# A change to a kernel

A Trainium2 kernel in raw Bass. Each change is traced through the code before it is run; then its result is given, and at the end why.

## The inputs

From the reference program:

~~~python
kernel_name = 'mk_flamingo_gated_d1_seqx_r2_573eb0'
~~~

The reference program's inputs, by name, type and shape:

~~~text
x: float32 [16, 512, 1024]
ctx_2048: float32 [16, 512, 1024]
g_xattn: float32 [1]
g_ffn: float32 [1]
L0_xattn_ssm_kernel: float32 [64, 1024]
L0_xattn_D: float32 [64]
L0_ffn_gate_w: float32 [1024, 7]
L0_ffn_expert_bias: float32 [7]
L0_ffn_shared_w1: float32 [1, 1024, 1024]
L0_ffn_shared_w2: float32 [1, 512, 1024]
L0_ffn_routed_w1: float32 [7, 1024, 1024]
L0_ffn_routed_w2: float32 [7, 512, 1024]
~~~

## The kernel

This version passes the check below. Parts that the changes do not touch are left out, as marked.

~~~python
import math
import numpy as np
import concourse.bass as bass
from concourse import mybir
from collections import namedtuple
from contextlib import ExitStack
F32 = mybir.dt.float32
F32R = mybir.dt.float32r
I32 = mybir.dt.int32
ALU = mybir.AluOpType
ACT = mybir.ActivationFunctionType
AX = mybir.AxisListType
P = 128
BANK = 512
HD = 8
PAIRS = HD * (HD + 1) // 2
EPS = 1e-5
LN = slice(0, 2)
# ... lines 19 to 24 stand in the diff
    def sb(self, name, shape, dt=F32):
        return self.ctx.enter_context(self.nc.sbuf_tensor(f"{self.tag}_{name}", shape, dt))
    def ps(self, name, shape, dt=F32):
        return self.ctx.enter_context(self.nc.psum_tensor(f"{self.tag}_{name}", shape, dt))
    def sem(self, name):
        return self.ctx.enter_context(self.nc.semaphore(f"{self.tag}_{name}"))
# ... lines 31 to 35 left out
def prepare_filters(nc, ssm_kernel, D, filt_hi, filt_lo, z_d, out):
    H, L = ssm_kernel.shape
    T = z_d.shape[0] - P
    BACK = 2 * P
    FROM = 3 * P
    with ExitStack() as ctx:
# ... lines 42 to 47 left out
        zero = m.sb("zero", [P, L])
        cleared, loaded, tapped, summed, rounded, split, zeroed, stored = (
            m.sem(n) for n in ("cleared", "loaded", "tapped", "summed", "rounded", "split", "zeroed", "stored"))
# ... lines 51 to 65 left out
        def _(dve):
# ... lines 67 to 77 left out
            nc.vector.tensor_tensor(lo[:, TAPS:PAD], both[:, :], hi[:, TAPS:PAD].bitcast(F32),
                                    ALU.subtract).then_inc(split, 1)
# ... lines 80 to 85 stand in the diff
    G = NT // 2
    E = gate_w.shape[1]
    NB = B // 2
    D1 = HD // 2 - 1
    RUN = HD * (D1 + 1)
    QX = HD + D1
    M = G * B
    HALF = L // 2
    GQ = 32
# ... lines 95 to 99 left out
    TW = 6 * P
# ... lines 101 to 107 left out
    def blocks(a):
        if a < G:
            return [("T", a - c, c) for c in range(a + 1)]
        near = [("T", a - c, c) for c in range(G, a + 1)]
        if a < G + 2:
            return [("S", a + 2 - c, c) for c in (2, 3)] + near
# ... lines 114 to 134 stand in the diff
        z = m.sb("z", [P, L])
        zT = m.sb("zT", [P, NT, P])
        ident = m.sb("ident", [P, P])
        gate_s = m.sb("gate_s", [P, NT, GQ])
# ... lines 139 to 142 left out
        tg = m.sb("tg", [P, 1])
        eps = m.sb("eps", [P, 1])
        minus_half = m.sb("minus_half", [P, 1])
        logit = m.sb("logit", [P, H, E])
        stats = m.sb("stats", [P, 2, 6])
        mv = m.sb("mv", [P, 2])
        sums = m.sb("sums", [P, 2])
# ... lines 150 to 156 stand in the diff
        psL = m.ps("psL", [P, BANK])
        const = m.sem("const")
        made = m.sem("made")
        gate = m.sem("gate")
# ... lines 161 to 165 left out
        x1_out, z_out, zT_out, l_out = m.sem("x1_out"), m.sem("z_out"), m.sem("zT_out"), m.sem("l_out")
        kx_set = m.sem("kx_set")
        kv_set = m.sem("kv_set")
        sq_set = m.sem("sq_set")
        hi_set, minus_set, lo_in = m.sem("hi_set"), m.sem("minus_set"), [m.sem(f"lo_in{k}") for k in range(2)]
        u_set, u_hi_set, u_lo_set = m.sem("u_set"), m.sem("u_hi_set"), m.sem("u_lo_set")
        v_done, v_set = m.sem("v_done"), m.sem("v_set")
        y_done, y_set = m.sem("y_done"), m.sem("y_set")
# ... lines 174 to 177 left out
        multiplied, added = m.sem("multiplied"), m.sem("added")
# ... lines 179 to 181 left out
        z_turned, zT_set = m.sem("z_turned"), m.sem("zT_set")
# ... lines 183 to 188 stand in the diff
        def keys_of(half):
            return slice((1 - half) * G, (2 - half) * G)
        def runs(t, half, offset, *dims):
            a = t[:, half * G:(half + 1) * G]
            return bass.AP(a.tensor, a.offset + offset, [a.ap[0], [QX, M], *dims])
        def wait(eng, sem, value):
            if not (isinstance(value, int) and value <= 0):
                eng.wait_ge(sem, value)
# ... lines 197 to 208 left out
        def _(sp):
# ... lines 210 to 232 left out
                sp.dma_start(z_rows[h], z[:, :]).then_inc(z_out, 16)
# ... lines 234 to 239 stand in the diff
            load_keys(1)
            load_sums(0)
            def step(h, u, ahead, back, back2):
                if back2:
# ... lines 244 to 251 stand in the diff
                    store_x1(h - 1)
# ... lines 253 to 262 stand in the diff
            sp.dma_start(logit_d, logit[:, :, :]).then_inc(l_out, 16)
            sp.wait_ge(zT_out, 16 * H)
# ... lines 265 to 323 left out
        def _(act):
# ... lines 325 to 392 left out
            def normal_x1(h):
                act.wait_ge(rooted[1], ROOT * h + ROOT)
                nc.scalar.activation(z[:, :], x1[:, :], ACT.Identity, bias=root[1][:, 1:2],
                                     scale=root[1][:, 0:1]).then_inc(z_set, 1)
            def columns(h, half):
                act.wait_ge(z_turned, 2 * h + half + 1)
                if half == 0:
                    wait(act, zT_out, 16 * h)
                    wait(act, parts_done, h)
                nc.scalar.activation(zT[:, half * G:(half + 1) * G, :].rearrange("p t n -> p (t n)"), psZ[:, :],
                                     ACT.Copy).then_inc(zT_set, 1)
            def gate_parts(h):
# ... lines 405 to 410 stand in the diff
            squares(0, 1)
# ... lines 412 to 418 left out
            def step(h, u, ahead, back, back2):
# ... lines 420 to 426 left out
                if ahead:
                    high(h + 1, 1 - u, 0)
                if back2:
                    columns(h - 2, 0)
# ... lines 431 to 436 stand in the diff
                if back2:
                    columns(h - 2, 1)
# ... lines 439 to 460 stand in the diff
                if ahead:
                    high_u(h + 1)
# ... lines 463 to 476 stand in the diff
                dve.wait_ge(x_in[u], uses(h, u))
                wait(dve, rooted[0], ROOT * h)
                for half in range(2):
                    nc.vector.bn_stats(stats[:, half, :], xn[u][:, half * HALF:(half + 1) * HALF]).then_inc(told, 1)
                dve.wait_ge(told, 3 * h + 2)
                dve.sem_inc(passed, 1)
                nc.vector.bn_aggr(mv[:, :], stats[:, :, :].rearrange("p a b -> p (a b)")).then_inc(told, 1)
            def differences(h):
                dve.wait_ge(kv_set, 2 * h + 1)
                dve.wait_ge(sq_set, 2 * h + 1)
# ... lines 487 to 504 left out
                def place(first, *dims):
                    return bass.AP(base.tensor, base.offset + first, [base.ap[0], [HD * HD, M], *dims])
# ... lines 507 to 524 left out
            def residual(h, u, half):
                cols = slice(half * HALF, (half + 1) * HALF)
                dve.wait_ge(o_turned, 2 * h + half + 1)
                if half == 0:
                    dve.wait_ge(x_in[u], uses(h, u))
                    wait(dve, x1_out, 16 * h)
                    wait(dve, z_set, h)
                    wait(dve, centered, h)
                nc.vector.scalar_tensor_tensor(out=x1[:, cols], in0=psO[:, :], scalar=tg[:, 0:1], in1=xn[u][:, cols],
                                               op0=ALU.mult, op1=ALU.add,
                                               accum_out=sums[:, half:half + 1]).then_inc(x1_set, 1)
            def logits(h):
                dve.wait_ge(l_done, h + 1)
                nc.vector.tensor_tensor(logit[:, h, :], psL[:, L_AT:L_AT + E], bias[:, :], ALU.add).then_inc(l_set, 1)
            def pairs(h, half):
                dve.wait_ge(kx_set, 2 * h + 2)
                wait(dve, lo_in[half], 16 * h)
                tiles = keys_of(half).start // G
                dst = kv[half][:, :, :, :].rearrange("p t b i -> p (t b) i")
                nc.vector.tensor_tensor(dst[:, :, HD:RUN].rearrange("p m (d i) -> p m d i", i=HD),
                                        runs(kx, tiles, 0, [0, D1], [1, HD]), runs(kx, tiles, 1, [1, D1], [1, HD]),
# ... lines 546 to 551 stand in the diff
            dve.wait_ge(made, 2)
            dve.sem_inc(passed, 1)
# ... lines 554 to 557 left out
            dve.wait_ge(gate, 1)
            dve.wait_ge(const, 48)
            def step(h, u, ahead, back, back2):
# ... lines 561 to 563 left out
                if back:
                    residual(h - 1, 1 - u, 0)
                    multiply(h - 1, 1 - u, 1)
# ... lines 567 to 574 stand in the diff
                if ahead:
                    differences(h + 1)
                add_up(h, 0)
# ... lines 578 to 589 stand in the diff
                cols = slice(d * P, (d + 1) * P)
                nc.tensor.matmul(acc, w_hi[:, cols], x_hi, start=start, stop=False, skip_group_check=True)
                nc.tensor.matmul(acc, w_hi[:, cols], x_lo, start=False, stop=False, skip_group_check=True)
                return nc.tensor.matmul(acc, w_lo[:, cols], x_hi, start=False, stop=stop, skip_group_check=True)
            def half_of(t, tile, half):
                return t[:, tile, half * NB:(half + 1) * NB, :].rearrange("p b i -> p (b i)")
            def conv(h, u, n, between=None):
# ... lines 597 to 604 left out
                parts = [terms[:2], terms[2:]] if n in (G, NT - 1) else [terms]
                for part in parts:
                    for half in range(2):
                        acc = psY[n % 2][:, half, 0:NB * PAIRS]
# ... lines 609 to 626 left out
            def shared(h, u, k):
                if k == 0:
                    pe.wait_ge(u_hi_set, h + 1)
                    pe.wait_ge(u_lo_set, h + 1)
                pe.wait_ge(y_set, NT * h + 3 + 2 * k)
                for half in range(2):
                    acc = psY[0][:, half, 0:NB * PAIRS]
                    for c in range(2):
                        last = thrice(acc, tz_hi[u], tz_lo[u], G + k - c, half_of(u_hi, 1 - c, half),
                                      half_of(u_lo, 1 - c, half), c == 0, c == 1)
                    last.then_inc(v_done, 1)
# ... lines 638 to 644 left out
            def turn_o(h, half):
                pe.wait_ge(added, 3 * (2 * h + half + 1))
                wait(pe, x1_set, 2 * h + half)
                for t in range(G):
                    last = nc.tensor.transpose(psO[:, t * P:(t + 1) * P], oT[half][:, t, :], ident[:, :])
                last.then_inc(o_turned, 1)
            def turn_z(h, half):
                pe.wait_ge(z_set, h + 1)
                wait(pe, zT_set, 2 * h + half)
                for t in range(G):
                    cols = slice(half * HALF + t * P, half * HALF + (t + 1) * P)
                    last = nc.tensor.transpose(psZ[:, t * P:(t + 1) * P], z[:, cols], ident[:, :])
                last.then_inc(z_turned, 1)
# ... lines 658 to 672 left out
            def step(h, u, ahead, back, back2):
# ... lines 674 to 694 left out
                conv(h, u, 5, turnings)
# ... lines 696 to 711 stand in the diff
            capacity, slots, H):
    D, F2 = shared_w1.shape[1:]
    F = F2 // 2
    E = routed_w1.shape[0]
    C, FC = D // P, F // P
    PARTS = (4, 3, 3)
    PER = sum(PARTS)
# ... lines 719 to 725 stand in the diff
    T = B * H * HD
    S = H * HD
    BITS = 30
    assert slots == PER * M and M <= P and HALF <= BANK and H % (2 * GT) == 0 and GT * P <= BANK
    assert PER % 2 == 0 and E % 2 == 1 and E >= 5 and E * H <= BANK
    o_half = [out[0:T, b * HALF:(b + 1) * HALF].rearrange("(b h j) l -> h b j l", b=B, j=HD) for b in range(2)]
    list_of = [list_d, nc.dram_tensor("list_e", (E * slots + P, 2), I32).ap()]
# ... lines 733 to 754 stand in the diff
        lists = [m.sb(f"lists{n}", [M, TILES, 2]) for n in range(2)]
        tokens = m.sb("tokens", [M, TILES], I32)
        nobody = m.sb("nobody", [M, TILES])
        scale = m.sb("scale", [M, TILES])
        stage_i = [m.sb(f"stage_i{n}", [P, 1], I32) for n in range(2)]
# ... lines 760 to 770 stand in the diff
        thr = m.sb("thr", [P, E], I32)
        cand = m.sb("cand", [P, E], I32)
        bit = m.sb("bit", [P, E], I32)
# ... lines 774 to 783 stand in the diff
            at = [0]
            def piece(*shape):
                n = int(np.prod(shape))
# ... lines 787 to 792 left out
        logit, beat, itok, iexp = early[0](H, E), early[0](E, H), early[0](H), early[0](E)
# ... lines 794 to 804 left out
        first, second, none, gap, weight = (late(H) for _ in range(5))
        psC = psT[:, 0, 0:E]
        psR = psT[:, 1, 0:E * H]
        const = m.sem("const")
        made = m.sem("made")
        gate = m.sem("gate")
        passed = m.sem("passed")
        logit_in = m.sem("logit_in")
        numbered = m.sem("numbered")
        negexp = m.sem("negexp")
# ... lines 815 to 819 left out
        w1_in = [m.sem(f"w1_in{j}") for j in range(FC)]
        w2_in = m.sem("w2_in")
        w1h_set, w1l_set = m.sem("w1h_set"), m.sem("w1l_set")
        w2h_set, w2l_set = m.sem("w2h_set"), m.sem("w2l_set")
        z_in = [m.sem(f"z_in{t}") for t in range(2)]
        z_got = [m.sem(f"z_got{t}") for t in range(2)]
        z_turned = m.sem("z_turned")
        zh_set, zl_set = m.sem("zh_set"), m.sem("zl_set")
        up_gate, up = m.sem("up_gate"), m.sem("up")
# ... lines 829 to 832 left out
        y_set = m.sem("y_set")
# ... lines 834 to 847 left out
        def wait(eng, sem, value):
            if not (isinstance(value, int) and value <= 0):
                eng.wait_ge(sem, value)
# ... lines 851 to 856 left out
        PLACES = [["scores"]] + [STEPS[a:a + EACH] for a in range(0, len(STEPS), EACH)] + [[]]
        LEAD = len(PLACES)
        assert LEAD == 9 and GS >= LEAD + 3 and (GS - 1 - LEAD) % 2 == 0
        def shared(k):
            return Grp("shared", k, GT * k, 0, GT, k % 2 if isinstance(k, int) else None, 0, k if isinstance(k, int) else 2)
# ... lines 862 to 906 left out
        def block_cols(j, b):
            return slice(b * F + j * P, b * F + (j + 1) * P)
        @block.sync
        def _(sp):
            def load_pair(n, j, src):
                if j < 2:
                    wait(sp, w2h_set, FC * n)
                    wait(sp, w2l_set, FC * n)
                else:
                    sp.wait_ge(w1h_set, 2 * FC * n + 2 * (j - 1))
                    sp.wait_ge(w1l_set, 2 * FC * n + 2 * (j - 1))
                for b in range(2):
                    sp.dma_start(raw1[j % 2][:, :, b, :],
                                 src[:, block_cols(j, b)].rearrange("(c p) f -> p c f", p=P)).then_inc(w1_in[j], 16)
# ... lines 921 to 924 left out
            def load_z(k, t):
                wait(sp, zh_set, GT * k + (t - 1))
                wait(sp, zl_set, GT * k + (t - 1))
                sp.dma_start(zin[t % 2][:, :], zT_d[GT * k + t].rearrange("p c n -> p (c n)")).then_inc(z_in[t % 2], 16)
            def half_of(t, half):
                return y[t % 2][:, half * HALF:(half + 1) * HALF]
            def residual(k, t, half):
                wait(sp, stored[t % 2][half], 16 * (GT // 2 * k + t // 2))
                sp.dma_start(half_of(t, half), o_half[half][GT * k + t]).then_inc(res_in[t % 2][half], 16)
# ... lines 934 to 945 left out
            def last_rows(k, ahead):
# ... lines 947 to 951 left out
                if ahead:
                    residual(k + 1, 0, 1)
                store(k, 3, 1)
# ... lines 955 to 972 stand in the diff
            load_w2(0, shared_w2[0])
            sp.wait_ge(rdone, SCORE_STEPS)
            for t in range(2):
                for half in range(2):
                    residual(0, t, half)
            load_z(1, 2)
            load_z(1, 3)
            load_z(2, 0)
            load_z(2, 1)
            def shared_rows(k):
                load_z(k + 1, 2)
                load_z(k + 1, 3)
# ... lines 985 to 1015 left out
        def _(pool):
# ... lines 1017 to 1091 left out
            one = expert_groups(1, 0)
# ... lines 1093 to 1099 left out
            two = expert_groups(2, 0)
# ... lines 1101 to 1104 left out
            last = expert_groups(E, 0)
            around(last, expert_groups(E - 1, 0)[-1], [None, None])
            for t in range(PARTS[-1]):
                scatter(last[-1], t)
        @block.scalar
        def _(act):
# ... lines 1111 to 1118 stand in the diff
                    if grp.kind == "routed":
                        act.wait_ge(down, 2 * (grp.tile - PARTS[0]))
                nc.scalar.activation(w2h[:, c, :], raw2[:, c, :], ACT.Copy).then_inc(w2h_set, 1)
            def split(grp, t):
                w = width(grp)
                cols = slice(t * w, (t + 1) * w)
                if grp.kind == "shared":
                    act.wait_ge(z_in[slot_at(grp, t)], 16 * round_at(grp, t) + 16)
                    nc.scalar.activation(zh[:, :, cols], zin[slot_at(grp, t)][:, :].rearrange("p (c n) -> p c n", c=C),
                                         ACT.Copy).then_inc(zh_set, 1)
                else:
                    act.wait_ge(z_turned, PER * (grp.n - 1) + (grp.at + t + 1))
                    nc.scalar.activation(zh[:, :, cols].rearrange("p (b c) n -> p b c n", b=2),
                                         psT[:, :, 0:C // 2 * w].rearrange("p b (c n) -> p b c n", n=w),
                                         ACT.Copy).then_inc(zh_set, 1)
            def swish(grp, j):
                w = width(grp) * grp.nt
                act.wait_ge(up_gate, FC * grp.k + (j + 1))
                wait(act, gated, FC * grp.k + j)
                nc.scalar.activation(act_s[:, 0:w], ps1[j % 2][:, 1, 0:w], ACT.Silu).then_inc(silu, 1)
            def high(grp, j):
# ... lines 1140 to 1145 stand in the diff
                    if cur.i == 1 and j == 0:
# ... lines 1147 to 1152 stand in the diff
                        split(nxt, t)
                        if turnover(cur, nxt) and t == 1:
                            w1_high(nxt.n, 0)
# ... lines 1156 to 1173 stand in the diff
            v = nc.vector
            done = [0]
# ... lines 1176 to 1254 left out
            def route(step):
# ... lines 1256 to 1301 left out
                elif step == "no first":
                    link(v.tensor_scalar(none, first, BIG, None, ALU.is_equal))
                    replace(first, 0)
                    dve.sem_inc(routed, 1)
# ... lines 1306 to 1313 stand in the diff
                nc.vector.tensor_tensor(w2l[:, c, :], raw2[:, c, :], w2h[:, c, :].bitcast(F32),
                                        ALU.subtract).then_inc(w2l_set, 1)
            def split(grp, t):
                w = width(grp)
                cols = slice(t * w, (t + 1) * w)
                dve.wait_ge(zh_set, grp.tile + (t + 1))
                if grp.kind == "shared":
                    nc.vector.tensor_tensor(zl[:, :, cols], zin[slot_at(grp, t)][:, :].rearrange("p (c n) -> p c n", c=C),
                                            zh[:, :, cols].bitcast(F32), ALU.subtract).then_inc(zl_set, 1)
                else:
                    nc.vector.tensor_tensor(zl[:, :, cols].rearrange("p (b c) n -> p b c n", b=2),
                                            psT[:, :, 0:C // 2 * w].rearrange("p b (c n) -> p b c n", n=w),
                                            zh[:, :, cols].rearrange("p (b c) n -> p b c n", b=2).bitcast(F32),
                                            ALU.subtract).then_inc(zl_set, 1)
# ... lines 1328 to 1338 left out
            def result(grp, t, half):
                s = slot_at(grp, t)
                dve.wait_ge(down, 2 * (grp.tile + t) + (half + 1))
                cols = slice(half * HALF, (half + 1) * HALF)
# ... lines 1343 to 1346 left out
                else:
                    r = PER * (grp.n - 1) + (grp.at + t)
                    dve.wait_ge(y_free[s], round_at(grp, t) + 1)
                    nc.vector.tensor_scalar(y[s][0:M, cols], ps2[0:M, half, 0:HALF], scale[:, bass.ds(r, 1)],
                                            None, ALU.mult).then_inc(y_set, 1)
            def weights_listed():
                dve.wait_ge(merged, 2)
                nc.vector.tensor_scalar(scale[:, :], scale[:, :], tg[0:M, 0:1], None, ALU.mult).then_inc(scaled, 1)
                dve.wait_ge(scaled, 1)
            def group(prev, cur, nxt):
                places = PLACES[cur.k] if cur.kind == "shared" and isinstance(cur.k, int) and cur.k < LEAD else []
                for j in range(FC):
                    gate_up(cur, j)
                    low(cur, j)
# ... lines 1361 to 1368 stand in the diff
                for what, t, half in window(prev, nxt):
                    if what == "tile":
                        split(nxt, t)
                        if turning and t == 1:
                            w1_low(nxt.n, 0)
                        if turning and t == nxt.nt - 1:
# ... lines 1375 to 1391 stand in the diff
                    result(expert_groups(E, 0)[-1], t, half)
        @block.tensor
        def _(pe):
            def turn(grp, t):
# ... lines 1396 to 1398 left out
                if not (isinstance(r, int) and r == 0):
                    pe.wait_ge(zh_set, grp.tile + t)
                    pe.wait_ge(zl_set, grp.tile + t)
                for c in range(C):
                    cc = c % (C // 2)
                    last = nc.tensor.transpose(psT[:, c // (C // 2), cc * M:(cc + 1) * M],
                                               zin[s][0:M, c * P:(c + 1) * P], ident[0:M, 0:M])
                last.then_inc(z_turned, 1)
            def first_product(grp, j, b):
# ... lines 1408 to 1418 stand in the diff
                if t == 0 and half == 0:
# ... lines 1420 to 1424 left out
                rows = slice(t * w, (t + 1) * w)
                wait(pe, y_set, 2 * (grp.tile + t) + (half - 1))
                acc = ps2[0:w, half, 0:HALF]
                cols = slice(half * HALF, (half + 1) * HALF)
                for f in range(FC):
                    nc.tensor.matmul(acc, hh[grp.u][:, f, rows], w2h[:, f, cols], start=(f == 0), stop=False)
                    nc.tensor.matmul(acc, hh[grp.u][:, f, rows], w2l[:, f, cols], start=False, stop=False)
                    last = nc.tensor.matmul(acc, hl[grp.u][:, f, rows], w2h[:, f, cols],
# ... lines 1433 to 1455 left out
            def group(prev, cur, nxt):
                places = PLACES[cur.k] if cur.kind == "shared" and isinstance(cur.k, int) and cur.k < LEAD else []
                pe.wait_ge(zh_set, cur.tile + cur.nt)
                pe.wait_ge(zl_set, cur.tile + cur.nt)
                left = list(places)
                for j in range(FC):
                    if cur.i == 0:
                        pe.wait_ge(w1h_set, 2 * FC * cur.n + 2 * (j + 1))
# ... lines 1464 to 1470 stand in the diff
                    if what == "tile":
# ... lines 1472 to 1478 left out
            last = expert_groups(E, 0)[-1]
# ... lines 1480 to 1482 left out
def build(nc, x, xT, cT, g_xattn, g_ffn, ssm_kernel, D, gate_w, expert_bias, shared_w1, shared_w2,
          routed_w1, routed_w2, out):
    B, S, L = x.shape
    H, T, E = S // HD, B * S, gate_w.shape[1]
    capacity = max(1, T // E)
    slots = -(-capacity // 10) * 10
    def scratch(name, shape, dt=F32):
        return nc.dram_tensor(name, shape, dt).ap()
    filt_hi, filt_lo = scratch("filt_hi", (H, PAD)), scratch("filt_lo", (H, PAD))
    z_d = scratch("z_d", (T + P, L))
    zT_d = scratch("zT_d", (H, P, L // P, P))
    logit_d = scratch("logit_d", (P, H, E))
# ... lines 1495 to 1501 left out
def head_tiles(a):
    B, S, L = a.shape
    return a.reshape(B, S // HD, HD, L // P, P).transpose(1, 4, 3, 0, 2).reshape(S // HD, P, L // P, B * HD)
def kernel(**inputs):
# ... lines 1506 to 1509 left out
    laid["xT"] = head_tiles(laid["x"])
    laid["cT"] = head_tiles(laid["ctx_2048"][:, :, ::-1])
    arrays, args = {}, []
    for name in _INS:
        a = np.ascontiguousarray(laid[name])
        arrays[f"in_{name}"] = a
        args.append(nc.dram_tensor(f"in_{name}", a.shape, mybir.dt.from_np(a.dtype), kind="ExternalInput").ap())
    B, S, L = laid["x"].shape
# ... lines 1518 to 1521 left out
~~~

## The check

Each version is built for the chip and then run in the instruction-level simulator with its race detector on. The run must end, and the outputs must be finite and agree with the reference within bounds. A version can fail by a data race, a semaphore race, a deadlock, NaN or inf, wrong values, a read of memory that it has not written, or a refusal by the build. The simulator fills memory that was never written with NaN and refuses most reads of bytes that still belong to an earlier tile. The race detector takes semaphore waits and drains, with what follows from them, as order. Queue order serves between TensorE's matmuls and transposes, except in the row-tile case below; on another engine it does not order a compute instruction's write after an earlier compute instruction's read, whatever the distance. It also counts as data races, when nothing orders them, two engines on one PSUM bank and 32-partition quadrant, reads included; two matmuls from different row tiles of one tiling mode into one bank and quadrant; and two Pool instructions in which different Q7 cores both read or both write the same 16 partitions, the cores being counted from each operand's start partition. A wait on an engine's compute instruction covers its earlier compute instructions. Most reads of SBUF or PSUM bytes last written under another tensor's name are refused, padding included.

## Change 1, to the kernel above

~~~diff
--- before.py
+++ after.py
@@ -19,6 +19,8 @@
 TAPS = 896
 SUMS = 768
 PAD = TAPS + SUMS
+GT = 4
+CONV = []
 class Pool:
     def __init__(self, nc, ctx, tag):
         self.nc, self.ctx, self.tag = nc, ctx, tag
@@ -80,6 +82,41 @@
             nc.vector.tensor_tensor(lo[:, 0:TAPS], full[:, 0:TAPS], hi[:, 0:TAPS].bitcast(F32),
                                     ALU.subtract).then_inc(split, 1)
 def gated_conv(nc, x, xT, cT, g_xattn, gate_w, expert_bias, filt_hi, filt_lo, z_d, zT_d, logit_d, out):
+    CONV.append((x, xT, cT, g_xattn, gate_w, expert_bias, filt_hi, filt_lo, z_d, zT_d, logit_d, out))
+class Shared:
+    def __init__(self, nc, ctx):
+        self.conv, self.ffn = {}, {}
+        m = Pool(nc, ctx, "mem")
+        def place(name, conv, ffn):
+            sizes = []
+            for tag, parts, found in (("att", conv, self.conv), ("moe", ffn, self.ffn)):
+                with ExitStack() as one:
+                    for part, shape, dt in parts:
+                        found[part] = Pool(nc, one, tag).sb(part, [P, *shape], dt)
+                sizes.append(sum(int(np.prod(shape)) for part, shape, dt in parts))
+            assert sizes[1] <= sizes[0]
+            m.sb(name, [P, sizes[0]])
+        wide, half, two = [8, P // HD, PAIRS], [4, P // HD, PAIRS], [2, P // HD, PAIRS]
+        query = [8, P // HD, HD + HD // 2 - 1]
+        w1 = [8, 2, P]
+        place("wide0", [("kv_hi0", wide, F32R), ("kv_lo0", wide, F32R)],
+              [("w1h0", w1, F32R), ("w1l0", w1, F32R), ("zl", [8, GT * P], F32R), ("zin0", [1024], F32)])
+        place("wide1", [("kv_hi1", wide, F32R), ("kv_lo1", wide, F32R)],
+              [("w1h2", w1, F32R), ("w1l2", w1, F32R), ("w1h3", w1, F32R), ("w1l3", w1, F32R), ("y1", [1024], F32)])
+        place("keys", [("kT", [8, P // HD, HD], F32), ("kx", query, F32), ("qx0", query, F32), ("diff", two, F32)],
+              [("raw", [4096], F32), ("aff", [448], F32), ("score", [448], F32)])
+        place("rows", [("tz_hi0", [6 * P], F32R), ("tz_lo0", [6 * P], F32R), ("xn0", [1024], F32)],
+              [("zin1", [1024], F32), ("hid", [GT * P], F32), ("y0", [1024], F32)])
+        place("pairs", [("kv0", half, F32), ("kv1", half, F32)],
+              [("zh", [8, GT * P], F32R), ("ones", [P], F32), ("same", [P], F32), ("before", [P], F32), ("under", [P], F32)])
+        place("outs", [("y0", half, F32), ("u_hi", two, F32R), ("u_lo", two, F32R)],
+              [("w1h1", w1, F32R), ("w1l1", w1, F32R), ("act_s", [GT * P], F32)])
+        self.acc = [m.ps(f"acc{u}", [P, 2, BANK]) for u in range(2)]
+        f = self.ffn
+        self.w1h, self.w1l = [f[f"w1h{j}"] for j in range(4)], [f[f"w1l{j}"] for j in range(4)]
+        self.zin, self.zh, self.zl = [f["zin0"], f["zin1"]], f["zh"], f["zl"]
+        self.raw1 = [f["raw"][:, q * 2048:(q + 1) * 2048].rearrange("p (c b f) -> p c b f", c=8, b=2) for q in range(2)]
+def conv_stage(nc, mem, w1, x, xT, cT, g_xattn, gate_w, expert_bias, filt_hi, filt_lo, z_d, zT_d, logit_d, out):
     B, S, L = x.shape
     H = S // HD
     NT = L // P
@@ -114,21 +151,19 @@
         return [("S", a - c, c) for c in (0, 1)] + near
     with ExitStack() as ctx:
         m = Pool(nc, ctx, "att")
-        xn = [m.sb(f"xn{u}", [P, L]) for u in range(2)]
+        old = mem.conv
+        xn = [old["xn0"], m.sb("xn1", [P, L])]
         xhat = m.sb("xhat", [P, L])
-        kT = m.sb("kT", [P, NT, B, HD])
-        kx = m.sb("kx", [P, NT, B, QX])
-        qx = [m.sb(f"qx{u}", [P, NT, B, QX]) for u in range(2)]
-        kv = [m.sb(f"kv{s}", [P, G, B, PAIRS]) for s in range(2)]
-        kv_hi = [m.sb(f"kv_hi{u}", [P, NT, B, PAIRS], F32R) for u in range(2)]
-        kv_lo = [m.sb(f"kv_lo{u}", [P, NT, B, PAIRS], F32R) for u in range(2)]
-        tz_hi = [m.sb(f"tz_hi{u}", [P, TW], F32R) for u in range(2)]
-        tz_lo = [m.sb(f"tz_lo{u}", [P, TW], F32R) for u in range(2)]
+        kT, kx = old["kT"], old["kx"]
+        qx = [old["qx0"], m.sb("qx1", [P, NT, B, QX])]
+        kv = [old["kv0"], old["kv1"]]
+        kv_hi = [old["kv_hi0"], old["kv_hi1"]]
+        kv_lo = [old["kv_lo0"], old["kv_lo1"]]
+        tz_hi = [old["tz_hi0"], m.sb("tz_hi1", [P, TW], F32R)]
+        tz_lo = [old["tz_lo0"], m.sb("tz_lo1", [P, TW], F32R)]
         sz_hi, sz_lo = m.sb("sz_hi", [P, SW], F32R), m.sb("sz_lo", [P, SW], F32R)
-        diff = m.sb("diff", [P, 2, B, PAIRS])
-        u_hi = m.sb("u_hi", [P, 2, B, PAIRS], F32R)
-        u_lo = m.sb("u_lo", [P, 2, B, PAIRS], F32R)
-        y = [m.sb(f"y{s}", [P, G, B, PAIRS]) for s in range(2)]
+        diff, u_hi, u_lo = old["diff"], old["u_hi"], old["u_lo"]
+        y = [old["y0"], m.sb("y1", [P, G, B, PAIRS])]
         prod = m.sb("prod", [P, M, HD * HD])
         oT = [m.sb(f"oT{s}", [P, G, B * HD]) for s in range(2)]
         x1 = m.sb("x1", [P, L])
@@ -150,7 +185,7 @@
         minus_mean = m.sb("minus_mean", [P, 1])
         square = m.sb("square", [P, 1])
         root = [m.sb(f"root{k}", [P, 2]) for k in range(2)]
-        psY = [m.ps(f"psY{u}", [P, 2, BANK]) for u in range(2)]
+        psY = mem.acc
         psQ = m.ps("psQ", [P, BANK])
         psO = m.ps("psO", [P, BANK])
         psZ = m.ps("psZ", [P, BANK])
@@ -183,6 +218,10 @@
         gate_clear, picked = m.sem("gate_clear"), m.sem("picked")
         parts_done, parts_set = m.sem("parts_done"), m.sem("parts_set")
         l_done, l_set = m.sem("l_done"), m.sem("l_set")
+        ffn_z_in = [m.sem(f"ffn_z_in{t}") for t in range(2)]
+        ffn_w1_in = [m.sem(f"ffn_w1_in{j}") for j in range(4)]
+        ffn_zh_set, ffn_zl_set = m.sem("ffn_zh_set"), m.sem("ffn_zl_set")
+        ffn_w1h_set, ffn_w1l_set = m.sem("ffn_w1h_set"), m.sem("ffn_w1l_set")
         ROOT = 3
         L_AT = BANK // 2
         block = ctx.enter_context(nc.Block())
@@ -234,6 +273,25 @@
             def store_zT(h):
                 sp.wait_ge(zT_set, 2 * h + 2)
                 sp.dma_start(zT_d[h], zT[:, :, :]).then_inc(zT_out, 16)
+            def load_ffn_z(t):
+                sp.wait_ge(y_done, NT * (H - 1))
+                wait(sp, ffn_zh_set, t - 1)
+                wait(sp, ffn_zl_set, t - 1)
+                sp.dma_start(mem.zin[t % 2][:, :], zT_d[t].rearrange("p c n -> p (c n)")).then_inc(ffn_z_in[t % 2], 16)
+            def load_ffn_w1(j):
+                if j < 2:
+                    sp.wait_ge(kv_set, 2 * H)
+                    sp.wait_ge(sq_set, 2 * H)
+                if j == 1:
+                    sp.wait_ge(multiplied, 2 * (H - 1))
+                    sp.wait_ge(u_hi_set, H)
+                    sp.wait_ge(u_lo_set, H)
+                wait(sp, ffn_w1h_set, 2 * (j - 1))
+                wait(sp, ffn_w1l_set, 2 * (j - 1))
+                for b in range(2):
+                    cols = slice((b * 4 + j) * P, (b * 4 + j + 1) * P)
+                    sp.dma_start(mem.raw1[j % 2][:, :, b, :],
+                                 w1[:, cols].rearrange("(c p) f -> p c f", p=P)).then_inc(ffn_w1_in[j], 16)
             load_keys(0)
             load_x(0, 0)
             load_filter(0, 0)
@@ -244,8 +302,17 @@
                     store_z(h - 2)
                 if not (isinstance(h, int) and h >= H - 2):
                     load_keys(h + 2)
+                if not ahead:
+                    sp.wait_ge(zT_out, 16 * (h - 2))
+                    load_ffn_z(0)
+                    load_ffn_w1(0)
+                    load_ffn_z(1)
+                    load_ffn_w1(1)
                 if back2:
                     store_zT(h - 2)
+                if not ahead:
+                    load_ffn_z(2)
+                    load_ffn_z(3)
                 if ahead:
                     load_filter(h + 1, 1 - u)
                 if back:
@@ -253,10 +320,13 @@
                 if ahead:
                     load_x(h + 1, 1 - u)
                     load_sums(h + 1)
+                else:
+                    load_ffn_w1(2)
             steady(sp, step)
             store_z(H - 2)
             store_zT(H - 2)
             store_x1(H - 1)
+            load_ffn_w1(3)
             store_z(H - 1)
             store_zT(H - 1)
             sp.wait_ge(l_set, H)
@@ -405,6 +475,21 @@
                 act.wait_ge(parts_done, h + 1)
                 wait(act, l_done, h)
                 nc.scalar.activation(part_s[:, :], psL[:, 0:P], ACT.Copy).then_inc(parts_set, 1)
+            def ffn_z_high(t):
+                act.wait_ge(ffn_z_in[t % 2], 16 * (t // 2) + 16)
+                if t == 0:
+                    act.wait_ge(lo_in[0], 16 * H)
+                    act.wait_ge(lo_in[1], 16 * H)
+                    act.wait_ge(u_set, H)
+                nc.scalar.activation(mem.zh[:, :, t * P:(t + 1) * P], mem.zin[t % 2][:, :].rearrange("p (c n) -> p c n", c=NT),
+                                     ACT.Copy).then_inc(ffn_zh_set, 1)
+            def ffn_w1_high(j, b):
+                act.wait_ge(ffn_w1_in[j], 32)
+                if j == 1:
+                    act.wait_ge(multiplied, 2 * (H - 1) + 1)
+                if j >= 2:
+                    act.wait_ge(y_done, NT * H)
+                nc.scalar.activation(mem.w1h[j][:, :, b, :], mem.raw1[j % 2][:, :, b, :], ACT.Copy).then_inc(ffn_w1h_set, 1)
             keys(0)
             keys_on(0)
             squares(0, 0)
@@ -431,6 +516,8 @@
                 conv_out(h, 2)
                 if ahead:
                     minus_high(h + 1, 1 - u, 0)
+                else:
+                    ffn_z_high(0)
                 conv_out(h, 3)
                 minus_v(h, 0, 0)
                 minus_v(h, 0, 1)
@@ -439,22 +526,32 @@
                 normal_x(h, u)
                 if ahead:
                     squares(h + 1, 1)
+                else:
+                    ffn_z_high(1)
                 conv_out(h, 4)
                 if back2:
                     gate_parts(h - 2)
                 queries(h, u, 0)
+                if not ahead:
+                    ffn_w1_high(0, 1)
                 queries(h, u, 1)
                 if ahead:
                     high(h + 1, 1 - u, 1)
+                else:
+                    ffn_w1_high(0, 0)
                 conv_out(h, 5)
                 minus_v(h, 1, 0)
                 minus_v(h, 1, 1)
                 if ahead:
                     minus_high(h + 1, 1 - u, 1)
+                else:
+                    ffn_z_high(2)
                 if back:
                     squares_x1(h - 1)
                 if more:
                     keys(h + 2)
+                if not ahead:
+                    ffn_z_high(3)
                 conv_out(h, 6)
                 if more:
                     keys_on(h + 2)
@@ -463,14 +560,20 @@
                 conv_out(h, 7)
             steady(act, step)
             normal_x1(H - 2)
+            ffn_w1_high(1, 1)
+            ffn_w1_high(1, 0)
             columns(H - 2, 0)
+            ffn_w1_high(2, 1)
+            ffn_w1_high(2, 0)
             columns(H - 2, 1)
             gate_parts(H - 2)
             squares_x1(H - 1)
             normal_x1(H - 1)
             columns(H - 1, 0)
+            ffn_w1_high(3, 1)
             columns(H - 1, 1)
             gate_parts(H - 1)
+            ffn_w1_high(3, 0)
         @block.vector
         def _(dve):
             def tell_x(h, u):
@@ -546,6 +649,19 @@
                                         ALU.mult)
                 nc.vector.tensor_tensor(dst[:, :, RUN:PAIRS], runs(kx, tiles, 0, [1, HD // 2]),
                                         runs(kx, tiles, HD // 2, [1, HD // 2]), ALU.mult).then_inc(kv_set, 1)
+            def ffn_z_low(t):
+                if t == 0:
+                    dve.wait_ge(y_done, NT * (H - 1))
+                dve.wait_ge(ffn_zh_set, t + 1)
+                cols = slice(t * P, (t + 1) * P)
+                nc.vector.tensor_tensor(mem.zl[:, :, cols], mem.zin[t % 2][:, :].rearrange("p (c n) -> p c n", c=NT),
+                                        mem.zh[:, :, cols].bitcast(F32), ALU.subtract).then_inc(ffn_zl_set, 1)
+            def ffn_w1_low(j, b):
+                dve.wait_ge(ffn_w1h_set, 2 * j + 2 - b)
+                if j == 1:
+                    dve.wait_ge(v_done, 4 * H)
+                nc.vector.tensor_tensor(mem.w1l[j][:, :, b, :], mem.raw1[j % 2][:, :, b, :],
+                                        mem.w1h[j][:, :, b, :].bitcast(F32), ALU.subtract).then_inc(ffn_w1l_set, 1)
             nc.vector.memset(gate_s[:, :, :], 0.0).then_inc(gate_clear, 1)
             pairs(0, 0)
             pairs(0, 1)
@@ -567,8 +683,16 @@
                     add_up(h - 1, 1)
                 if ahead:
                     pairs(h + 1, 1)
+                else:
+                    ffn_z_low(0)
+                    ffn_z_low(1)
+                    ffn_w1_low(0, 1)
                 if back:
                     residual(h - 1, 1 - u, 1)
+                if not ahead:
+                    ffn_w1_low(0, 0)
+                    ffn_z_low(2)
+                    ffn_z_low(3)
                 multiply(h, u, 0)
                 if back2:
                     logits(h - 2)
@@ -578,12 +702,18 @@
                 if ahead:
                     low_u(h + 1)
             steady(dve, step)
-            residual(H - 1, 1, 0)
             multiply(H - 1, 1, 1)
             add_up(H - 1, 1)
+            residual(H - 1, 1, 0)
+            residual(H - 1, 1, 1)
+            ffn_w1_low(1, 1)
+            ffn_w1_low(1, 0)
             logits(H - 2)
-            residual(H - 1, 1, 1)
+            ffn_w1_low(2, 1)
+            ffn_w1_low(2, 0)
+            ffn_w1_low(3, 1)
             logits(H - 1)
+            ffn_w1_low(3, 0)
         @block.tensor
         def _(pe):
             def thrice(acc, w_hi, w_lo, d, x_hi, x_lo, start, stop):
@@ -696,16 +826,35 @@
                 shared(h, u, 1)
                 conv(h, u, 6)
                 conv(h, u, 7)
+            def ffn_product(j, b, first, behind):
+                if first == 0:
+                    wait(pe, y_set, NT * H if j == 1 else NT * H - 1)
+                    pe.wait_ge(ffn_zh_set, GT)
+                    pe.wait_ge(ffn_zl_set, GT)
+                    pe.wait_ge(ffn_w1h_set, 2 * j + 2 - b)
+                    pe.wait_ge(ffn_w1l_set, 2 * j + 2 - b)
+                acc = psY[j][:, b, :]
+                for c in range(first, behind):
+                    nc.tensor.matmul(acc, mem.w1h[j][:, c, b, :], mem.zh[:, c, :], start=(c == 0), stop=False)
+                    nc.tensor.matmul(acc, mem.w1h[j][:, c, b, :], mem.zl[:, c, :], start=False, stop=False)
+                    nc.tensor.matmul(acc, mem.w1l[j][:, c, b, :], mem.zh[:, c, :], start=False, stop=(c == NT - 1))
             steady(pe, step)
+            ffn_product(0, 1, 0, NT)
+            turn_z(H - 2, 0)
             turn_o(H - 1, 0)
-            turn_z(H - 2, 0)
+            ffn_product(0, 0, 0, 4)
             turn_z(H - 2, 1)
+            ffn_product(0, 0, 4, NT)
+            turn_o(H - 1, 1)
             gates(H - 2)
-            turn_o(H - 1, 1)
+            ffn_product(1, 1, 0, NT)
             sum_gates(H - 2)
             turn_z(H - 1, 0)
+            ffn_product(1, 0, 0, 4)
             turn_z(H - 1, 1)
+            ffn_product(1, 0, 4, 6)
             gates(H - 1)
+            ffn_product(1, 0, 6, NT)
             sum_gates(H - 1)
 Grp = namedtuple("Grp", "kind k tile at nt u n i")
 def experts(nc, zT_d, z_d, logit_d, list_d, g_ffn, shared_w1, shared_w2, routed_w1, routed_w2, out,
@@ -719,7 +868,6 @@
     NG = len(PARTS)
     M = slots // PER
     TILES = E * PER
-    GT = 4
     GS = H // GT
     HALF = D // 2
     B = P // HD
@@ -733,22 +881,19 @@
     def rows_of(n):
         return list_of[n][0:E * slots, :].rearrange("(r q) c -> q r c", q=M)
     with ExitStack() as ctx:
+        mem = Shared(nc, ctx)
+        conv_stage(nc, mem, shared_w1[0], *CONV.pop())
+        assert C == 8 and FC == 4 and GT * P == BANK
         m = Pool(nc, ctx, "moe")
-        w1h = m.sb("w1h", [P, C, F2], F32R)
-        w1l = m.sb("w1l", [P, C, F2], F32R)
+        new = mem.ffn
+        w1h, w1l, raw, raw1, zin, zh, zl = mem.w1h, mem.w1l, new["raw"], mem.raw1, mem.zin, mem.zh, mem.zl
         w2h = m.sb("w2h", [P, FC, D], F32R)
         w2l = m.sb("w2l", [P, FC, D], F32R)
-        raw = m.sb("raw", [P, FC * D])
-        raw1 = [raw[:, q * C * 2 * P:(q + 1) * C * 2 * P].rearrange("p (c b f) -> p c b f", c=C, b=2) for q in range(2)]
         raw2 = raw[:, :].rearrange("p (c n) -> p c n", c=FC)
-        zin = [m.sb(f"zin{t}", [P, D]) for t in range(2)]
-        zh = m.sb("zh", [P, C, GT * P], F32R)
-        zl = m.sb("zl", [P, C, GT * P], F32R)
-        act_s = m.sb("act_s", [P, GT * P])
-        hid = m.sb("hid", [P, GT * P])
+        act_s, hid = new["act_s"], new["hid"]
         hh = [m.sb(f"hh{u}", [P, FC, GT * P], F32R) for u in range(2)]
         hl = [m.sb(f"hl{u}", [P, FC, GT * P], F32R) for u in range(2)]
-        y = [m.sb(f"y{t}", [P, D]) for t in range(2)]
+        y = [new["y0"], new["y1"]]
         ident = m.sb("ident", [P, P])
         g = m.sb("g", [P, 1])
         tg = m.sb("tg", [P, 1])
@@ -760,11 +905,10 @@
         stage_p = [m.sb(f"stage_p{n}", [P, 2], I32) for n in range(2)]
         get_i = [m.sb(f"get_i{t}", [M, 1], I32) for t in range(2)]
         add_i = [m.sb(f"add_i{t}", [M, 1], I32) for t in range(2)]
-        ps1 = [m.ps(f"ps1_{j}", [P, 2, BANK]) for j in range(2)]
+        ps1 = mem.acc
         ps2 = m.ps("ps2", [P, 2, BANK])
         psT = m.ps("psT", [P, 2, BANK])
-        aff = m.sb("aff", [P, E, H])
-        score = m.sb("score", [P, E, H])
+        aff, score = (new[n][:, 0:E * H].rearrange("p (e h) -> p e h", e=E) for n in ("aff", "score"))
         token = m.sb("token", [P, H])
         spare = m.sb("spare", [P, H])
         base = m.sb("base", [P, E])
@@ -774,10 +918,7 @@
         count = m.sb("count", [P, E])
         keep = m.sb("keep", [P, E])
         room = m.sb("room", [P, E])
-        ones = m.sb("ones", [P, P])
-        same = m.sb("same", [P, P])
-        before = m.sb("before", [P, P])
-        under = m.sb("under", [P, P])
+        ones, same, before, under = new["ones"], new["same"], new["before"], new["under"]
         slot_of = m.sb("slot_of", [P, H, 2], I32)
         pay = m.sb("pay", [P, H, 2, 2], I32)
         def carve(area):
@@ -955,18 +1096,14 @@
                 if ahead:
                     residual(k + 1, 1, 0)
                     residual(k + 1, 1, 1)
-            load_z(0, 0)
-            load_pair(0, 0, shared_w1[0])
-            load_z(0, 1)
+            for t in range(2):
+                sp.sem_inc(z_in[t], 16 * GT // 2)
+            for j in range(FC):
+                sp.sem_inc(w1_in[j], 32)
+            load_z(1, 0)
+            load_z(1, 1)
             sp.dma_start(logit, logit_d).then_inc(logit_in, 16)
             sp.dma_start(g[:, :], g_ffn.rearrange("(a e) -> a e", a=1).to_broadcast([P, 1])).then_inc(const, 16)
-            load_pair(0, 1, shared_w1[0])
-            load_z(0, 2)
-            load_z(0, 3)
-            load_pair(0, 2, shared_w1[0])
-            load_pair(0, 3, shared_w1[0])
-            load_z(1, 0)
-            load_z(1, 1)
             sp.wait_ge(list_made, 4)
             for n in range(2):
                 sp.dma_start(rows_of(n), lists[0][:, :, :].bitcast(I32)).then_inc(list_init, 16)
@@ -1111,8 +1248,7 @@
             def w1_high(n, j):
                 act.wait_ge(w1_in[j], 32 * (n + 1))
                 for b in range(2):
-                    nc.scalar.activation(w1h[:, :, block_cols(j, b)], raw1[j % 2][:, :, b, :],
-                                         ACT.Copy).then_inc(w1h_set, 1)
+                    nc.scalar.activation(w1h[j][:, :, b, :], raw1[j % 2][:, :, b, :], ACT.Copy).then_inc(w1h_set, 1)
             def w2_high(grp, c):
                 if c == 0:
                     act.wait_ge(w2_in, 16 * (grp.n + 1))
@@ -1140,6 +1276,12 @@
                 w = width(grp) * grp.nt
                 act.wait_ge(gated, FC * grp.k + (j + 1))
                 nc.scalar.activation(hh[grp.u][:, j, 0:w], hid[:, 0:w], ACT.Copy).then_inc(hh_set, 1)
+            def first_affinities():
+                act.wait_ge(const, 16)
+                nc.scalar.activation(tg[:, :], g[:, :], ACT.Tanh).then_inc(gate, 1)
+                act.wait_ge(logit_in, 16)
+                nc.scalar.activation(aff[:, :, :], logit.rearrange("p h e -> p e h"), ACT.Exp,
+                                     scale=-1.0).then_inc(negexp, 1)
             def group(prev, cur, nxt):
                 for j in range(FC):
                     swish(cur, j)
@@ -1147,6 +1289,8 @@
                         for c in range(FC):
                             w2_high(cur, c)
                     high(cur, j)
+                    if prev is None and j == 1:
+                        first_affinities()
                 if nxt:
                     act.wait_ge(up, FC * cur.k + FC)
                     for t in range(nxt.nt):
@@ -1156,18 +1300,8 @@
                     if turnover(cur, nxt):
                         for j in range(1, FC):
                             w1_high(nxt.n, j)
-            zero = shared(0)
-            split(zero, 0)
-            w1_high(0, 0)
-            for t in range(1, GT):
-                split(zero, t)
-            for j in range(1, FC):
-                w1_high(0, j)
-            act.wait_ge(const, 16)
-            nc.scalar.activation(tg[:, :], g[:, :], ACT.Tanh).then_inc(gate, 1)
-            act.wait_ge(logit_in, 16)
-            nc.scalar.activation(aff[:, :, :], logit.rearrange("p h e -> p e h"), ACT.Exp,
-                                 scale=-1.0).then_inc(negexp, 1)
+            act.sem_inc(zh_set, GT)
+            act.sem_inc(w1h_set, 2 * FC)
             schedule(act, group)
         @block.vector
         def _(dve):
@@ -1306,8 +1440,7 @@
             def w1_low(n, j):
                 for b in range(2):
                     dve.wait_ge(w1h_set, 2 * FC * n + (2 * j + b + 1))
-                    cols = block_cols(j, b)
-                    nc.vector.tensor_tensor(w1l[:, :, cols], raw1[j % 2][:, :, b, :], w1h[:, :, cols].bitcast(F32),
+                    nc.vector.tensor_tensor(w1l[j][:, :, b, :], raw1[j % 2][:, :, b, :], w1h[j][:, :, b, :].bitcast(F32),
                                             ALU.subtract).then_inc(w1l_set, 1)
             def w2_low(grp, c):
                 dve.wait_ge(w2h_set, FC * grp.n + (c + 1))
@@ -1361,8 +1494,9 @@
                     if cur.i == 1 and j == 0:
                         for c in range(FC):
                             w2_low(cur, c)
-                    for step in places[2 * j:2 * j + 2]:
-                        route(step)
+                    if prev is not None:
+                        for step in places[2 * j:2 * j + 2]:
+                            route(step)
                 if cur.kind == "routed" and isinstance(cur.n, int) and cur.n == 1 and cur.i == 1:
                     weights_listed()
                 turning = turnover(cur, nxt)
@@ -1375,17 +1509,15 @@
                             w1_low(nxt.n, 1)
                     else:
                         result(prev, t, half)
+                if prev is None:
+                    for step in places:
+                        route(step)
+                    dve.wait_ge(gate, 1)
                 if turning:
                     for j in range(2, FC):
                         w1_low(nxt.n, j)
-            zero = shared(0)
-            split(zero, 0)
-            w1_low(0, 0)
-            for t in range(1, GT):
-                split(zero, t)
-            for j in range(1, FC):
-                w1_low(0, j)
-            dve.wait_ge(gate, 1)
+            dve.sem_inc(zl_set, GT)
+            dve.sem_inc(w1l_set, 2 * FC)
             schedule(dve, group)
             for t in range(PARTS[-1]):
                 for half in range(2):
@@ -1408,11 +1540,10 @@
                 w = width(grp) * grp.nt
                 w += w % 2
                 acc = ps1[j % 2][:, b, 0:w]
-                cols = block_cols(j, b)
                 for c in range(C):
-                    nc.tensor.matmul(acc, w1h[:, c, cols], zh[:, c, 0:w], start=(c == 0), stop=False)
-                    nc.tensor.matmul(acc, w1h[:, c, cols], zl[:, c, 0:w], start=False, stop=False)
-                    last = nc.tensor.matmul(acc, w1l[:, c, cols], zh[:, c, 0:w], start=False, stop=(c == C - 1))
+                    nc.tensor.matmul(acc, w1h[j][:, c, b, :], zh[:, c, 0:w], start=(c == 0), stop=False)
+                    nc.tensor.matmul(acc, w1h[j][:, c, b, :], zl[:, c, 0:w], start=False, stop=False)
+                    last = nc.tensor.matmul(acc, w1l[j][:, c, b, :], zh[:, c, 0:w], start=False, stop=(c == C - 1))
                 last.then_inc(up_gate if b == 1 else up, 1)
             def second_product(grp, t, half):
                 w = width(grp)
@@ -1464,7 +1595,10 @@
                         pe.wait_ge(w1l_set, 2 * FC * cur.n + 2 * (j + 1))
                     wait(pe, gated, FC * cur.k + (j - 1))
                     for b in (1, 0):
-                        first_product(cur, j, b)
+                        if prev is None and j < 2:
+                            pe.sem_inc(up_gate if b == 1 else up, 1)
+                        else:
+                            first_product(cur, j, b)
                         if j > 0 and left:
                             sum_partitions(left.pop(0))
                 for what, t, half in window(prev, nxt):
~~~

### Trace

1. Hunks in order.
 - `GT`, `CONV`: globals; `gated_conv` now only records its arguments.
 - `Shared`: conv and expert tensors placed over each other in six areas, plus PSUM `acc`.
 - `conv_stage`: takes aliased `xn0`, `kT`, `kx`, `qx0`, `kv`, `kv_hi/lo`, `tz_*0`, `diff`, `u_*`, `y0`; `psY = mem.acc`; new `ffn_*` semaphores.
 - SP: `load_ffn_z`, `load_ffn_w1` in the last step and after it.
 - ACT and DVE: `ffn_z_high/low`, `ffn_w1_high/low`; DVE tail reordered.
 - PE: `ffn_product` into `psY[0]`, `psY[1]`.
 - `experts`: aliased tensors, `ps1 = mem.acc`, per-`j` weights.
 - Expert SP: initial loads replaced by `sem_inc`; `load_z(1, 0)`, `load_z(1, 1)` moved first.
 - Expert ACT: `first_affinities` at `j == 1` of group 0.
 - Expert DVE: group 0 routes moved behind the window loop; `wait_ge(gate, 1)` moved there.
 - Expert PE: group 0, `j < 2` becomes `sem_inc`.

2. Do the areas match? With B=16, `wide` is 8*16*36 = 4608 words.
 - wide0: 9216 against 2048+2048+4096+1024 = 9216. wide1: 9216 against 4*2048+1024 = 9216.
 - keys: 1024+1408+1408+1152 = 4992 against 4096+448+448 = 4992.
 - rows: 768+768+1024 = 2560 against 1024+512+1024.
 - pairs: 4608 against 4096+512. outs: 2304+1152+1152 = 4608 against 2048+2048+512.
 Every area fills exactly, so each stage's sum is what it was before. PSUM is 4 banks of `acc` plus 4 in either stage, 8 in all. Closed.

3. Does `load_ffn_z` overwrite live data? `zin0` lies in `kv_lo0` and `zin1` over `tz_hi0/tz_lo0`, both of head H-2. `sp.wait_ge(y_done, NT * (H - 1))` covers PE's reads of that head. The source rows `zT_d[0..3]` are covered by `zT_out` at 16*(H-3). Tiles 2 and 3 wait for `ffn_zh_set` and `ffn_zl_set` at 1 and 2. This closes.

4. Does `load_ffn_w1` overwrite live keys? `raw1[0]` covers `kT` and part of `kx`; `kv_set` and `sq_set` at 2H are the last readers. `raw1[1]` covers the rest of `kx`, `qx0` and part of `diff`; `multiplied` at 2(H-1) and `u_hi_set`, `u_lo_set` at H cover these, provided `multiplied` rises once per call, in left-out lines. Reloads j=2 and j=3 wait for both ffn weight semaphores at 2 and 4, the counts after the two splits of the same half of `raw`.

5. Are the split results safe? `zh` over `kv0/kv1` waits for `lo_in` at 16H and `u_set` at H. `zl` waits for `y_done`. `w1h1` over `y0` waits for `multiplied` at 2(H-1)+1; `w1l1` over `u_hi/u_lo` waits for `v_done` at 4H. `w1h2/3` wait for `y_done` at NT*H. The b=1, b=0 order matches `2 * j + 2 - b`.

6. Is there a cycle in the conv tail? DVE's `residual(H-1,1,1)` needs `turn_o(H-1,1)`, which follows `turn_z(H-2,1)`, which needs ACT `columns(H-2,0)`, which follows `ffn_w1_high(1,*)`. Those need `multiplied` from DVE's step, already issued. `ffn_product(1,1)` needs `ffn_w1_low(1,1)`, after the residuals, with no edge back. No cycle is visible. `ffn_product(0,*)` waits for `y_set` at NT*H-1, so bank pair 0 is free while ACT may read pair 1.

7. Expert stage, semaphore values: `z_in[t]` starts at 16*4//2 = 32, `w1_in[j]` at 32, `zh_set` and `zl_set` at 4, `w1h_set` and `w1l_set` at 8. These equal what the removed group 0 loads and splits left. The Trainium skill asks for a DMA semaphore that is 0 at its first DMA use; here it is 32, a multiple of 16, and the waits of group 1 add up to 48. That is a small risk of its own.

8. Group 0 on PE: `up_gate` and `up` get 1 each for j=0 and j=1, then products j=2, 3 wait for `gated` 1 and 2. ACT and DVE find the accumulators of the conv stage under the same name. Good up to the window.

9. What does group 1's input need? SP's order is `load_z(1, 0)`, `load_z(1, 1)`, logits, `g`, `list_made` and list stores, `load_w2(0, ...)`, then `sp.wait_ge(rdone, SCORE_STEPS)`, the residuals, and only then `load_z(1, 2)`. After the first two loads, `z_in[0]` is 32+16 = 48. ACT's `split(nxt, 2)` for group 1 is the fourth use of slot 0, round 3, and waits for 16*3+16 = 64. It cannot run until SP passes the `rdone` wait.

10. Who raises `rdone`? The routing chain on DVE: `PLACES[0]` is `["scores"]`, and `SCORE_STEPS` names its count. Before the change it ran inside `for j in range(FC)`, at j=0, ahead of the window. Now `if prev is not None` skips it there, and `if prev is None: for step in places: route(step)` stands after the whole window loop.

11. Does DVE get through the window first? `split(nxt, t)` does `dve.wait_ge(zh_set, grp.tile + (t + 1))`. For t=0 and 1 this is 5 and 6, met from `load_z(1, 0)` and `load_z(1, 1)`. For t=2 it is 7, which needs ACT's `split(nxt, 2)`, thus `z_in[0]` at 64, thus `load_z(1, 2)`, thus `rdone`, thus DVE's `route("scores")`, which is behind this same wait in DVE's queue. The cycle is closed.

12. Could the window hold fewer than four tiles for `prev` None? Its body is left out, but PE's group 1 waits for `zl_set` at `cur.tile + cur.nt` = 8, and DVE's only printed splits are in that loop. Could `rdone` rise elsewhere? The lines of `link` are left out, but the count named after the scores points to this chain, and the printed start of the DVE stream now has only two `sem_inc`.

13. Forecast: the conv-side aliasing appears ordered, and nothing there fails earlier. In expert group 0, DVE would wait for tile 2 of group 1, ACT for its load, and SP for the scores DVE has not started. This holds on every schedule, so a hang is expected; the remaining doubt is in the unprinted `window` and `rdone` lines.

Verdict before the run: it deadlocks (chance of passing: 14 in 100).

### Result

The version deadlocked.

~~~text
DeadlockException: Deadlock detected!
simulate(): machine quiescent with 19 timeline(s) still parked — deadlock:
  core 0 I-4479: parked on SemWait { wait: SyncWait { sync_type: semaphore, id: 176, ant_name: Some("moe_rdone"), wait_mode: sem_ge_imm, wait_value: Some(31), wait_reg: None }, receive_overhead_ns: 0 }
  core 0 I-5071: parked on SemWait { wait: SyncWait { sync_type: semaphore, id: 179, ant_name: Some("moe_routed"), wait_mode: sem_ge_imm, wait_value: Some(1), wait_reg: None }, receive_overhead_ns: 8 }
  core 0 I-5967: parked on SemWait { wait: SyncWait { sync_type: semaphore, id: 189, ant_name: Some("moe_z_in0"), wait_mode: sem_ge_imm, wait_value: Some(64), wait_reg: None }, receive_overhead_ns: 8 }
  core 0 I-7038: parked on SemWait { wait: SyncWait { sync_type: semaphore, id: 194, ant_name: Some("moe_zh_set"), wait_mode: sem_ge_imm, wait_value: Some(7), wait_reg: None }, receive_overhead_ns: 7 }
[cut]
~~~

## Why change 1 failed

Another version passed the same check. Against the failing version:

~~~diff
--- before.py
+++ after.py
@@ -1108,12 +1108,12 @@
             for n in range(2):
                 sp.dma_start(rows_of(n), lists[0][:, :, :].bitcast(I32)).then_inc(list_init, 16)
             load_w2(0, shared_w2[0])
+            load_z(1, 2)
+            load_z(1, 3)
             sp.wait_ge(rdone, SCORE_STEPS)
             for t in range(2):
                 for half in range(2):
                     residual(0, t, half)
-            load_z(1, 2)
-            load_z(1, 3)
             load_z(2, 0)
             load_z(2, 1)
             def shared_rows(k):
~~~

The DVE `group` for group 0 now skips its routing in the `for j` loop (`if prev is not None:`). It runs `route(step)` only after the `window` loop, under `if prev is None:`.

Inside that window DVE's `split(nxt, 2)` waits for `zh_set` at 4 + 3 = 7. ACT's `split(nxt, 2)` must supply that count, and it waits for `z_in[0]` at 16*3 + 16 = 64. The semaphore stands at 32 + 16 = 48 after `load_z(1, 0)`. The missing 16 come from `load_z(1, 2)`, which SP issues only after `sp.wait_ge(rdone, SCORE_STEPS)`. `rdone` is raised by the scores that DVE has not reached. The message shows these waits: `moe_rdone` 31, `moe_z_in0` 64, `moe_zh_set` 7.

In the passing kernel the same SP order was safe, because `PLACES[0]`, the scores, ran at j = 0, ahead of the window.

The repair puts `load_z(1, 2)` and `load_z(1, 3)` ahead of the `rdone` wait. They then need only `zh_set` and `zl_set` at 5 and 6, which tiles 0 and 1 of group 1 give. This is a cure, since the edge is gone. The deciding rule comes from the code: each engine's stream stops at its unmet wait. A chip would hang on the same cycle of waits (not run).

The trace in hindsight. The forecast was right, by the real cause. Steps 9 to 11 decided it, and the message repeats their 64 and 7. One phrase is loose: step 7 says that the waits of group 1 add up to 48, which holds for tiles 0 and 1 only; tiles 2 and 3 wait for 64, as step 9 says of tile 2. Steps 10 and 12 rested on left-out lines for `rdone` and `window`. The parked `moe_zh_set` 7 confirms the window, and the parked `moe_rdone` with the pass of the repair bears out `rdone`. The message puts `SCORE_STEPS` at 31. Step 4 took the rise of `multiplied` from left-out lines; the pass of the repaired version supports it in the simulator. The conv-side orders of steps 3 to 6 stand unchanged in that passing version. So does the risk of step 7, `z_in` at 32 before its first DMA in this stage. The Trainium skill's DMA page, "DMA: Bandwidth & Descriptors", asks for 0 there, and the simulator pass does not settle that for a chip.

To carry over. When work that raises a semaphore is moved behind a loop of waits on one engine, follow each wait in that loop through the other engines' queues, DMA issue order included, to see whether any stands behind that same semaphore.
